# A change to a kernel

A Trainium2 kernel in raw Bass. Each change is traced through the code before it is run; then its result is given, and at the end why.

## The inputs

From the reference program:

~~~python
kernel_name = 'mk_recurrent_d1_jaxref_r2_0768df'
_drawn_inputs = setup_inputs
def setup_inputs(seed: int=0):
    np.random.seed(seed)
    _w = jnp.asarray
    def _L0_attn_setup():
        import jax, jax.numpy as jnp
        import numpy as np
        B, T, D, R = (8, 1024, 1024, 4)
        key = jax.random.key(seed)
        ks = jax.random.split(key, 9)
        u = jax.random.normal(ks[0], (B, T, D), dtype=jnp.float32)
        a = 3.0 + 0.2 * jax.random.uniform(ks[1], (D,), dtype=jnp.float32)
        b = 0.02 * jax.random.normal(ks[2], (D,), dtype=jnp.float32)
        c = 0.02 * jax.random.normal(ks[3], (D,), dtype=jnp.float32)
        d = 0.02 * jax.random.normal(ks[4], (D,), dtype=jnp.float32)
        gate_w = jax.random.normal(ks[5], (D, D), dtype=jnp.float32) / np.float32(np.sqrt(D))
        gate_b = jnp.zeros((D,), dtype=jnp.float32)
        d_lr_u = 0.02 * jax.random.normal(ks[6], (D, R), dtype=jnp.float32)
        d_lr_v = 0.02 * jax.random.normal(ks[7], (R, D), dtype=jnp.float32)
        return {'u': u, 'a': a, 'b': b, 'c': c, 'd': d, 'gate_w': gate_w, 'gate_b': gate_b, 'd_lr_u': d_lr_u, 'd_lr_v': d_lr_v}
    _L0_attn_in = _L0_attn_setup()
    def _L0_ffn_setup():
        import jax, jax.numpy as jnp
        import numpy as np
        TOP_K = 2
        key = jax.random.key(seed)
        ks = jax.random.split(key, 5)
        B, S, D, INTER, E = (4, 1024, 1024, 1024, 8)
        x = jax.random.normal(ks[0], (B, S, D), dtype=jnp.float32)
        w1 = jax.random.normal(ks[1], (INTER, D), dtype=jnp.float32) * (1.0 / np.sqrt(D))
        w3 = jax.random.normal(ks[2], (INTER, INTER), dtype=jnp.float32) * (1.0 / np.sqrt(INTER))
        w2 = jax.random.normal(ks[3], (D, INTER), dtype=jnp.float32) * (1.0 / np.sqrt(INTER))
        wr = jax.random.normal(ks[4], (E, D), dtype=jnp.float32) * (1.0 / np.sqrt(D))
        return {'x': x, 'w1': w1, 'w3': w3, 'w2': w2, 'wr': wr}
    _L0_ffn_in = _L0_ffn_setup()
    _d = {'L0_attn_u': _L0_attn_in['u'], 'L0_attn_a': _L0_attn_in['a'], 'L0_attn_b': _L0_attn_in['b'], 'L0_attn_c': _L0_attn_in['c'], 'L0_attn_d': _L0_attn_in['d'], 'L0_attn_gate_w': _L0_attn_in['gate_w'], 'L0_attn_gate_b': _L0_attn_in['gate_b'], 'L0_attn_d_lr_u': _L0_attn_in['d_lr_u'], 'L0_attn_d_lr_v': _L0_attn_in['d_lr_v'], 'L0_ffn_w1': _L0_ffn_in['w1'], 'L0_ffn_w3': _L0_ffn_in['w3'], 'L0_ffn_w2': _L0_ffn_in['w2'], 'L0_ffn_wr': _L0_ffn_in['wr']}
    _x0 = _d['L0_attn_u']
    _d['L0_attn_u'] = jax.random.normal(jax.random.fold_in(jax.random.key(seed), 1), (4, 1024, 1024), dtype=_x0.dtype)
    del _x0
    return _d
def setup_inputs(seed=0):
    import zlib
    import numpy as np
    out = dict(_drawn_inputs(seed))
    spreads = {'L0_attn_gate_b': (0.0, 0.8)}
    factors = {'L0_attn_a': 8.0,
     'L0_attn_b': 8.0,
     'L0_attn_c': 8.0,
     'L0_attn_gate_w': 4.385,
     'L0_attn_d_lr_u': 8.0,
     'L0_attn_d_lr_v': 8.0,
     'L0_ffn_w1': 7.842,
     'L0_ffn_w3': 2.955,
     'L0_ffn_wr': 8.0}
    for name, (base, spread) in spreads.items():
        noise = np.random.default_rng([zlib.crc32(name.encode()), seed]).standard_normal(out[name].shape)
        drawn = base * np.exp(spread * noise) if base else spread * noise
        out[name] = jnp.asarray(drawn.astype(out[name].dtype))
    for name, factor in factors.items():
        out[name] = (out[name] * factor).astype(out[name].dtype)
    return out
~~~

## The kernel

This version passes the check below. Parts that the changes do not touch are left out, as marked.

~~~python
from contextlib import ExitStack
import concourse.bass as bass
from concourse import mybir
P = 128
D = 1024
KT = D // P
TOK = 4096
SEQ = 1024
UT = 1024
HT = 512
E = 8
RANK = 4
EPS = 1e-5
Q = 32
NQ = P // Q
QC = D // NQ
NU = 4
GATE = 4
L2 = 5
NN = L2 + NU
BATCH = (1, 2, 0, 3)
RAW = 2
SOURCE = {L2: 2, L2 + 1: 3, L2 + 2: 0, L2 + 3: 1}
FOLDED = tuple(n for n in SOURCE if SOURCE[n] < RAW)
JOBS = [(u, r) for u in (2, 3, 0, 1) for r in range(KT)] + [("wr", 0)]
JOBS += [("w1", r) for r in range(KT)]
PLACES = 9
BANKS = 5
# ... lines 29 to 42 left out
PLACE = (
# ... lines 44 to 55 left out
    dict(a=(1, 38), c=(6, 38), h0=(7, 39), l0=(8, 39), b=(4, 40), d=(3, 40), h1=(0, 41), l1=(2, 41), f=(5, ("p", 5)),
         p=(7, 42), h2=(8, 42), h3=(0, 43), h4=(2, 43), h5=(8, 44), h6=(5, 44)),
    dict(a=(0, 45), c=(4, 45), h0=(2, 46), l0=(6, 46), b=(8, 47), d=(1, 47), h1=(5, 48), l1=(3, 48), f=(7, ("p", 6)),
         p=(2, 49), h2=(6, 49), h3=(5, 50), h4=(3, 50), h5=(6, 51), h6=(7, 51)),
    dict(a=(5, 52), c=(8, 52), h0=(3, 53), l0=(4, 53), b=(6, 54), d=(0, 54), h1=(7, 55), l1=(1, 55), f=(2, ("p", 7)),
# ... lines 61 to 66 stand in the diff
        self.seen = {}
    def wait_ge(self, sem, value):
        if value > self.seen.get(id(sem), 0):
            self.seen[id(sem)] = value
            self.eng.wait_ge(sem, value)
def counts(*names):
    return {name: k + 1 for k, name in enumerate(names)}
# ... lines 74 to 89 left out
TILES = [(n, p, j) for n in range(NN) for p in range(7) for j in range(4)]
# ... lines 91 to 93 left out
HI = counts(*((0, i) for i in (2, 4, 5, 6)), *((n, i) for n in range(1, NN) for i in range(7)))
LO = HI
TS = counts(*((0, k) for k in (2, 4, 1)), *((n, k) for n in range(1, NN) for k in (1, 2, 4, 3)))
SS = counts(*((0, k) for k in (1, 2, 4)), *((w, k) for w in (1, 2) for k in (1, 3, 2, 4)))
WH = counts(*((0, p) for p in (4, 2, 5, 6)), *((1, p) for p in range(5)), (2, 0), (1, 5), (2, 1), (1, 6),
            *((2, p) for p in range(2, 7)))
WO = counts(*((0, p) for p in (2, 4, 5, 6)), *((w, p) for w in (1, 2) for p in range(7)))
# ... lines 101 to 107 stand in the diff
PIECES = {"a": 4, "c": 2}
PART = counts(*((b, k) for b in "ac" for k in range(PIECES[b])))
HALVES = (slice(0, 2), slice(2, 4))
def program(nc, x, xT, xa, wB, w11, w1, wr, w2T, small, out):
    loads, loaded = {}, [0] * PLACES
    for n in range(NN):
# ... lines 114 to 121 left out
    for n in range(NN):
# ... lines 123 to 129 left out
    xh_d = nc.dram_tensor("xh_d", (2, 2, P, 4, HT), F32).ap()
    H_d = nc.dram_tensor("H_d", (NU, 2, 2, P, 4, HT), F32).ap()
    sw_d = nc.dram_tensor("sw_d", (E, 1), F32).ap()
    mv_d = nc.dram_tensor("mv_d", (2 * NU, 2, HT), F32).ap()
    with ExitStack() as ctx:
        def sb(name, shape, dt=F32):
            return ctx.enter_context(nc.sbuf_tensor(name, shape, dt))
        def ps(name, shape):
            return ctx.enter_context(nc.psum_tensor(name, shape, F32))
        def sem(name):
            return ctx.enter_context(nc.semaphore(name))
        def both(name):
            with nc.sbuf_tensor(name + "f", [P, 4, HT], F32) as f:
                pass
            return f, sb(name + "r", [P, 4, HT], F32R)
        with nc.sbuf_tensor("w2f", [P, KT, D], F32) as w2f:
# ... lines 146 to 148 left out
        for q in range(PLACES):
            if q == TAIL:
                with nc.sbuf_tensor("tail", [P, 4, HT], F32) as tail:
                    pass
            X.append(both(f"x{q}"))
        s1 = sb("s1", [P, 4, HT])
        u3 = sb("u3", [P, 4, HT])
        rows = sb("rows", [P, 2, D])
        bcs = [sb(f"bc{h}", [P, 2, HT]) for h in range(2)]
# ... lines 158 to 164 stand in the diff
        nm = sb("nm", [P, 1])
        acs = sb("acs", [P, 2 * NU, 2, 4])
        ws = sb("ws", [P, KT])
        wrs = sb("wrs", [P, 1])
        sw = sb("sw", [P, E])
        hb = sb("hb", [P, KT])
        aa = sb("aa", [P, KT])
        us = sb("us", [P, 2, KT])
        um = sb("um", [P, KT])
        prs = sb("prs", [P, RANK])
        rr = sb("rr", [P, RANK])
        de = sb("de", [P, KT])
        ug8 = sb("ug8", [P, KT, E])
        y = sb("y", [P, KT, Q])
        mvs = sb("mvs", [P, Q])
        def w_f(p, part):
            return W[p][part][0][:, :, :]
        def w_r(p, part):
            return W[p][part][1][:, :, :]
        def w_from(w, p):
            return {0: w_f(2, 1), 1: w_f(6, 1), 2: w_f(6, 0)}.get(p, w_f(p, 1)) if w == 0 else w_f(p, 1)
        def piece(buf, c0, m, n):
            return buf[:, c0:c0 + m * n].rearrange("p (m n) -> p m n", n=n)
        Pz = bcs[0][:, :, :].rearrange("p a n -> p (a n)").rearrange("p (t q) -> p t q", q=Q)
        st0 = bcs[1][:, 0, :]
        ones = lg[:, P:2 * P]
        routes = bcs[1][:, :, :].rearrange("p a n -> p (a n)")
        chosen = [piece(routes, c, TOK // P, E) for c in (0, 256)]
        rest = piece(routes, 512, TOK // P, E)
        top = piece(routes, 768, 2, TOK // P)
        g12 = piece(routes, 832, 2, TOK // P)
        dl, th = routes[:, 896:928], routes[:, 928:960]
        tag = routes[:, 960:992]
        Gt, Gi, pr = piece(st0, 128, KT, E), piece(st0, 192, KT, E), piece(st0, 256, KT, RANK)
# ... lines 199 to 206 stand in the diff
        lgp = [ps(f"lgp{i}", [P, HT]) for i in range(2)]
        spare = ps("spare", [P, HT])
        acc = [lgp[1], spare]
        s_row = [sem(f"s_row{i}") for i in range(2)]
# ... lines 211 to 217 stand in the diff
        s_ln = sem("s_ln")
        s_dv = sem("s_dv")
        s_hi = sem("s_hi")
        s_lo = sem("s_lo")
        s_t = sem("s_t")
        s_x0 = {b: [sem(f"s_x0{b}{k}") for k in range(PIECES[b])] for b in "ac"}
        s_w0 = {b: [sem(f"s_w0{b}{k}") for k in range(PIECES[b])] for b in "ac"}
        s_xh0 = sem("s_xh0")
# ... lines 226 to 231 stand in the diff
        s_sd = sem("s_sd")
        s_wq = sem("s_wq")
        s_wz = sem("s_wz")
        s_wh = sem("s_wh")
# ... lines 236 to 251 left out
        s_ph = sem("s_ph")
# ... lines 253 to 264 left out
        s_one = sem("s_one")
# ... lines 266 to 271 left out
        s_x8 = sem("s_x8")
        s_oz = sem("s_oz")
        s_ft = sem("s_ft")
        s_fm = sem("s_fm")
        s_fe = sem("s_fe")
        s_fin = sem("s_fin")
# ... lines 278 to 283 stand in the diff
            on.wait_ge(s_row[q % 2], 16 * (q // 2 + 1))
        def job_done(on, q):
            on.wait_ge(s_st2, q + 1)
        def part(v, b, k):
            m = 4 // PIECES[b]
# ... lines 289 to 293 left out
        def in_group(v, q):
            return v.rearrange("p (j q i) -> p q j i", q=NQ, i=Q)[:, q, :, :]
        def done(g):
            return 4 * (g + 1)
        def vacated(on, n, name):
# ... lines 299 to 308 left out
            elif isinstance(was, tuple):
# ... lines 310 to 313 left out
        def raw_in(on, n, b):
            if n == 0 and b in "ac":
# ... lines 316 to 328 left out
        def w_in(on, w, i):
            if w == 0 and i < 2:
                b = "ac"[i]
                on.wait_ge(s_wo0, PART[(b, PIECES[b] - 1)])
# ... lines 333 to 336 left out
        def part_in(on, b, k):
            on.wait_ge(s_xo0, PART[(b, k)])
            on.wait_ge(s_wo0, PART[(b, k)])
# ... lines 340 to 347 left out
        def c_buf(n, i, j):
            if i == 1 and n >= L2:
# ... lines 350 to 354 left out
            return xf(n, "o")[:, j, :] if n < L2 else xt[:, j, :]
# ... lines 356 to 362 left out
        def c_gone(on, n, i, j):
# ... lines 364 to 372 left out
            else:
                on.wait_ge(s_ph, PH[(n, i)])
# ... lines 375 to 394 left out
        ending = [bank[(NN - 1, 6, j)] for j in range(4)]
        FB = [b for b in range(BANKS) if b not in ending][0]
# ... lines 397 to 401 left out
        def _(eng):
            on = Waits(eng)
            def row(q):
                if q >= 2:
                    job_done(on, q - 2)
                of, r = JOBS[q]
                if of == "wr":
                    src = wr
                elif of == "w1":
                    src = w1[r * P:(r + 1) * P, :]
                else:
                    r0 = BATCH[of] * SEQ + r * P
                    src = x[r0:r0 + P, :]
                eng.dma_start(job_buf(q)[0:E, :] if of == "wr" else job_buf(q), src).then_inc(s_row[q % 2], 16)
            def sums_out():
                job_done(on, JOBS.index(("wr", 0)))
                eng.dma_start(sw_d, wrs[0:E, :]).then_inc(s_sws, 16)
# ... lines 419 to 421 left out
            def first_block(b, k):
                src = xa[k] if b == "a" else part(xT[BATCH[0], 1, 0], b, k)
                eng.dma_start(part(xf(0, b), b, k), src).then_inc(s_x0[b][k], 16)
            def first_weights(b, k):
                src = w11[k] if b == "a" else part(wB[0, 0, 1], b, k)
                eng.dma_start(part(w_from(0, "ac".index(b)), b, k), src).then_inc(s_w0[b][k], 16)
            def weights(w, p, o, k):
                if w:
                    on.wait_ge(s_mm, done(7 * ((GATE, L2)[w - 1] - 1) + p))
# ... lines 431 to 449 left out
            def stats_out(s):
                on.wait_ge(s_mvs, MV[s])
                to = mv_d[s].rearrange("r (t q i) -> q (r t) i", q=NQ, i=Q)
                for q in range(NQ):
                    eng.dma_start(to[q], mvs[Q * q:Q * q + 8, :]).then_inc(s_mvd, 16)
            def stats_back(n, h):
                s = 2 * n + h if n < GATE else 2 * SOURCE[n] + h
                on.wait_ge(s_mvd, 16 * NQ * MV[s])
# ... lines 458 to 475 left out
            def copy(s):
                r0, r1 = max(E, s * P), (s + 1) * P
                eng.dma_start(out[r0:r1, :], x[r0:r1, :]).then_inc(s_cp, 16)
            for b in "ac":
                for k in range(PIECES[b]):
                    first_block(b, k)
                    first_weights(b, k)
# ... lines 483 to 489 left out
            for t in range(4, len(TILES)):
# ... lines 491 to 498 left out
                if n in (GATE, L2) and at == (0, 0):
                    weights(n - 3, 6, 1, 2)
                if GATE <= n < NN - 1:
# ... lines 502 to 504 left out
                late = m > L2
# ... lines 506 to 518 left out
                elif m < NN:
# ... lines 520 to 548 left out
                if n == GATE - 1 and at == (3, 0):
                    sums_back()
                if (n, p, j) in save_at:
                    save(save_at[(n, p, j)])
                if n == NN - 1:
# ... lines 554 to 560 stand in the diff
                            eng.dma_start(w2f[:, 4 * r:4 * r + 4, :],
                                          w2T.rearrange("(k p) n -> p k n", p=P)[:, 4 * r:4 * r + 4, :]).then_inc(s_w2, 16)
                    if at == (3, 2):
                        on.wait_ge(s_oz, 1)
# ... lines 565 to 588 stand in the diff
                count[0] += 1
                ins.then_inc(s_po, 1)
                on.wait_ge(s_po, count[0])
            def deviations(s):
                job_done(on, 4 * MV[s] - 1)
                eng.tensor_scalar(mvu[:, s, 0:4], acs[:, s, 0, :], 1.0 / D, None, ALU.mult)
                link(eng.tensor_scalar(mvu[:, s, 4:8], acs[:, s, 1, :], 1.0 / D, EPS, ALU.mult, ALU.add))
                eng.tensor_tensor(mvu[:, s, 4:8], mvu[:, s, 4:8], mhalf[:, :], ALU.pow).then_inc(s_mv, 1)
            for s in MV:
                deviations(s)
            on.wait_ge(s_ln, LN[(GATE - 1, "d")])
# ... lines 600 to 606 stand in the diff
            count = [0]
            def link(ins):
# ... lines 609 to 615 stand in the diff
                of, r = JOBS[q]
                buf = job_buf(q)
                if of == "w1":
                    eng.activation(buf, buf, ACT.Copy, accum_out=ws[:, r:r + 1]).then_inc(s_st2, 1)
                    return
                if of == "wr":
                    eng.activation(buf[0:E, :], buf[0:E, :], ACT.Copy, accum_out=wrs[0:E, :]).then_inc(s_st2, 1)
                    return
                total, square = (acs[:, 2 * of + r // 4, e, r % 4:r % 4 + 1] for e in range(2))
                link(eng.activation(buf, buf, ACT.Copy, accum_out=total))
                link(eng.activation(nm[:, :], total, ACT.Copy, scale=-1.0 / D))
                eng.activation(buf, buf, ACT.Square, bias=nm[:, 0:1], accum_out=square).then_inc(s_st2, 1)
            def first_block(b, k):
                on.wait_ge(s_x0[b][k], 16)
                eng.activation(part(xr(0, "h" + "01"[b == "c"]), b, k), part(xf(0, b), b, k), ACT.Copy).then_inc(s_xh0, 1)
# ... lines 631 to 636 stand in the diff
                on.wait_ge(s_td, e + 1)
                of = HALVES[e]
                eng.activation(xr(0, "h3")[:, of, :], xf(0, "f")[:, of, :], ACT.Copy).then_inc(s_hq, 1)
            def weights3(e):
                on.wait_ge(s_sd, e + 1)
                of = HALVES[e]
                eng.activation(w_r(3, 0)[:, of, :], w_f(3, 1)[:, of, :], ACT.Copy).then_inc(s_wq, 1)
# ... lines 644 to 646 left out
            def high(n, i):
# ... lines 648 to 652 left out
                eng.activation(xr(n, f"h{i}"), xf(n, x_from(n, i)), ACT.Copy).then_inc(s_hi, 1)
            def weights(w, p):
# ... lines 655 to 660 left out
                eng.activation(w_r(p, 0), w_from(w, p), ACT.Copy).then_inc(s_wh, 1)
            def evict(n, i, j):
                bk = main[bank[(n, i, j)]][:, :]
                if i == 0:
# ... lines 665 to 667 left out
                    eng.activation(s1[:, j, :], bk, ACT.Copy).then_inc(s_pa, 1)
                elif (n, i) == (0, 3):
                    on.wait_ge(s_mm, mm(n, i, j))
                    c_gone(on, 0, 1, j)
                    eng.activation(u3[:, j, :], bk, ACT.Copy).then_inc(s_p3, 1)
                elif i == 1:
                    on.wait_ge(s_mm, mm(n, i, j))
                    if n >= L2:
# ... lines 676 to 681 left out
                    elif n < RAW:
                        eng.activation(c_buf(n, i, j), bk, ACT.Copy).then_inc(s_pa, 1)
# ... lines 684 to 696 left out
                    o, h = OUT_OF[i]
                    eng.dma_start(H_d[n, o, h, :, j, :], c_buf(n, i, j)).then_inc(
                        s_ss[j] if i == 6 else s_sg[j] if i == 4 else s_su[j], 16)
            for k in range(PIECES["a"]):
                first_block("a", k)
# ... lines 702 to 710 stand in the diff
            for e in range(2):
                high3(e)
            for t in range(4, len(TILES)):
                n, p, j = TILES[t]
                at, m = (p, j), n + 1
# ... lines 716 to 740 left out
                if n > L2 and at == (0, 0):
# ... lines 742 to 749 left out
                if at == (0, 0) and n == GATE:
                    on.wait_ge(s_cst, 16)
                    eng.activation(hb[:, :], cst[:, CG:CG + KT], ACT.Copy, scale=0.5).then_inc(s_hb, 1)
                    eng.activation(aa[:, :], cst[:, CA:CA + KT], ACT.Tanh).then_inc(s_hb, 1)
# ... lines 754 to 756 left out
                if at == (1, 1) and n in (GATE, L2):
                    weights(n - 3, 3)
                if at == ((1, 2) if n < L2 else (2, 0)):
                    high(n, 3)
                if at == ((2, 0) if n < L2 else (2, 2)):
                    high(n, 4)
                if at == ((2, 2) if n < L2 else (3, 0)):
                    high(n, 5)
                if at == ((3, 0) if n < L2 else (3, 2)):
# ... lines 766 to 772 left out
                elif m < NN:
                    if at == (5, 0):
                        high(m, 0)
                    if at == (6, 0) and m <= L2:
# ... lines 777 to 782 left out
                if n in (GATE, L2):
# ... lines 784 to 790 left out
                        weights(n - 3, 6)
                if (n, p, j) in job_at:
                    row_sums(job_at[(n, p, j)])
            evict(NN - 1, 6, 3)
# ... lines 795 to 802 stand in the diff
            def three(o, sh, sl_, mh, ml, first, last):
                eng.matmul(o, sh, mh, start=first, stop=False, skip_group_check=True)
# ... lines 805 to 813 stand in the diff
                out_of = [main[bank[(0, 0, j)]][:, :] for j in range(4)]
# ... lines 815 to 822 stand in the diff
                        eng.matmul(out_of[j], wh[:, k, js[j]], xl[:, k, :], start=False, stop=False, skip_group_check=True)
                    on.wait_ge(s_wo0, PART[("a", 0)])
                    for j in range(4):
                        eng.matmul(out_of[j], wl[:, k, js[j]], xh[:, k, :], start=False, stop=False, skip_group_check=True)
                    return
                part_in(on, "a", k)
                for j in range(4):
                    ins = three(out_of[j], wh[:, k, js[j]], wl[:, k, js[j]], xh[:, k, :], xl[:, k, :], False, False)
                    if k == 3:
                        ins.then_inc(s_mm, 1)
            def second_product(k):
                xh, xl = xr(0, "h1"), xr(0, "l1")
                wh, wl = w_r(1, 0), w_r(1, 1)
                part_in(on, "c", k * PIECES["c"] // 4)
                for j in range(4):
                    bank_free(on, 0, 1, j)
                    js = slice(j * P, (j + 1) * P)
                    ins = three(main[bank[(0, 1, j)]][:, :], wh[:, k, js], wl[:, k, js], xh[:, k, :], xl[:, k, :],
                                False, k == 3)
                    if k == 3:
                        ins.then_inc(s_mm, 1)
            def product(n, i, j):
                w = layer_of(n)
                o = main[bank[(n, i, j)]][:, :]
# ... lines 847 to 851 left out
                wh, wl = w_r(i, 0), w_r(i, 1)
                js = slice(j * P, (j + 1) * P)
                begins, ends = (i in [c[e] for c in chains(n)] for e in (0, -1))
                for k in range(4):
# ... lines 856 to 859 left out
                    if n < L2:
                        ins = three(o, wh[:, k, js], wl[:, k, js], xh[:, k, :], xl[:, k, :], first, last)
                    else:
                        ins = three(o, xh[:, k, js], xl[:, k, js], wh[:, k, :], wl[:, k, :], first, last)
                ins.then_inc(s_mm, 1)
            def logits(n, b):
                kh, h = BLK[b]
                on.wait_ge(s_cst, 16)
                raw_in(on, n, b)
                if n and kh == 0:
                    on.wait_ge(s_rt, 2 * n + h - 1)
                for k in range(4):
                    for q in range(NQ):
                        ins = eng.matmul(lgp[h][Q * q:Q * (q + 1), 0:P].rearrange("p (j i) -> p j i", i=Q),
                                         wr32[:, 4 * kh + k, :], in_group(xf(n, b)[:, k, :], q),
                                         start=(kh == 0 and k == 0), stop=(kh == 1 and k == 3))
                ins.then_inc(s_lq, 1)
            def aggregate(n, i, of):
                o, h = OUT_OF[i]
                on.wait_ge(s_pz, 2)
                on.wait_ge(s_rt, 2 * NU)
                u = SOURCE[n]
                for j in of:
                    c_ready(on, n, i, j)
                    for q in range(NQ):
                        ins = eng.matmul(acc[o][Q * q:Q * (q + 1), 0:P].rearrange("p (k i) -> p k i", i=Q),
# ... lines 886 to 898 stand in the diff
            for k in range(4):
                first_product(k)
            for k in range(4):
                second_product(k)
            for t in range(7, len(TILES)):
                n, p, j = TILES[t]
                at = (p, j)
                if (n, p) != (0, 1):
                    product(*tile_of(t))
                if n == 0:
# ... lines 909 to 921 stand in the diff
                    on.wait_ge(s_um, 1)
                    on.wait_ge(s_one, 1)
                    on.wait_ge(s_rt, 2 * NU)
                    eng.matmul(lgp[0][:, 0:RANK], ones, prs[:, :], start=True, stop=True).then_inc(s_at, 1)
# ... lines 926 to 941 stand in the diff
            count = [0]
            def link(ins):
                count[0] += 1
                ins.then_inc(s_dv, 1)
# ... lines 946 to 948 left out
            def stats_turned(s):
                on.wait_ge(s_mv, MV[s])
                on.wait_ge(s_po, 3)
                if MV[s] > 1:
                    on.wait_ge(s_mvd, 16 * NQ * (MV[s] - 1))
                eng.transpose(mvs[:, :], mvu[:, s, :]).then_inc(s_mvs, 1)
            def first_block(b, k):
                on.wait_ge(s_xh0, PART[(b, k)])
                h = "01"[b == "c"]
                tt(part(xr(0, "l" + h), b, k), part(xf(0, b), b, k), part(xr(0, "h" + h), b, k).bitcast(F32),
# ... lines 959 to 964 stand in the diff
            def difference(e):
                for b in "bd":
                    raw_in(on, 0, b)
                of = HALVES[e]
                tt(xf(0, "f")[:, of, :], xf(0, "d")[:, of, :], xf(0, "b")[:, of, :], ALU.subtract).then_inc(s_td, 1)
            def low3(e):
                on.wait_ge(s_hq, e + 1)
                vacated(on, 0, "l3")
                of = HALVES[e]
                tt(xr(0, "l3")[:, of, :], xf(0, "f")[:, of, :], xr(0, "h3")[:, of, :].bitcast(F32),
                   ALU.subtract).then_inc(s_lz, 1)
            def weights_difference(e):
                for s in s_w0["a"]:
                    on.wait_ge(s, 16)
                on.wait_ge(s_wl[5], wloads[(0, 5)])
                of = HALVES[e]
                tt(w_f(3, 1)[:, of, :], w_f(2, 1)[:, of, :], w_f(5, 1)[:, of, :], ALU.subtract).then_inc(s_sd, 1)
            def low_weights3(e):
                on.wait_ge(s_wq, e + 1)
                of = HALVES[e]
                tt(w_r(3, 1)[:, of, :], w_f(3, 1)[:, of, :], w_r(3, 0)[:, of, :].bitcast(F32), ALU.subtract).then_inc(s_wz, 1)
            def normalize(n, b):
# ... lines 987 to 989 left out
                mean, rstd = (bcs[h][:, r, :].unsqueeze(1).to_broadcast([P, 4, HT]) for r in range(2))
                link(tt(xf(n, b), xf(n, b), mean, ALU.subtract))
                tt(xf(n, b), xf(n, b), rstd, ALU.mult).then_inc(s_ln, 1)
            def fold(n, b):
# ... lines 994 to 998 left out
                mean, rstd = bcs[1][:, 0, :], bcs[1][:, 1, :].unsqueeze(1).to_broadcast([P, 4, HT])
                for j in range(4):
                    o = 4 * kh + j
                    ins = eng.scalar_tensor_tensor(v[:, j, :], mean, ws[:, o:o + 1], v[:, j, :], ALU.mult, ALU.subtract)
                link(ins)
# ... lines 1004 to 1021 left out
            def x_sum(n, k):
# ... lines 1023 to 1030 left out
                elif k == 1:
# ... lines 1032 to 1038 left out
                    else:
                        on.wait_ge(s_xo0, PART[("a", 3)])
# ... lines 1041 to 1064 left out
                else:
# ... lines 1066 to 1070 left out
                    else:
                        on.wait_ge(s_xo0, PART[("c", 1)])
# ... lines 1073 to 1077 left out
            def w_sum(w, k):
                def lo_of(p):
                    return w_f(p, 1)
                if k == 1:
# ... lines 1082 to 1085 left out
                    else:
                        for p in (3, 4):
                            on.wait_ge(s_wl[p], wloads[(w, p)])
                        on.wait_ge(s_mm, done(7 * ((GATE, L2)[w - 1] - 1) + 5))
# ... lines 1090 to 1094 left out
                elif k == 2:
# ... lines 1096 to 1098 left out
                    tt(w_from(w, 2), lo_of(5), lo_of(2), ALU.subtract).then_inc(s_s, 1)
                else:
                    on.wait_ge(s_s, SS[(w, 2)])
                    if w == 0:
                        on.wait_ge(s_wo0, PART[("c", 1)])
                    else:
                        on.wait_ge(s_wl[6], wloads[(w, 6)])
                    tt(lo_of(6), lo_of(6), w_from(w, 2), ALU.subtract).then_inc(s_s, 1)
            def low_weights(w, p):
                on.wait_ge(s_wh, WH[(w, p)])
                if p == 2:
                    on.wait_ge(s_s, SS[(w, 4 if w else 2)])
                elif p == 5:
                    on.wait_ge(s_s, SS[(w, 2)])
                elif p == 4:
                    on.wait_ge(s_s, SS[(w, 1)])
                tt(w_r(p, 1), w_from(w, p), w_r(p, 0).bitcast(F32), ALU.subtract).then_inc(s_wo, 1)
            def evict(n, i, j):
                if i < 2 or (n, i) == (0, 3):
                    return
                bk = main[bank[(n, i, j)]][:, :]
# ... lines 1120 to 1124 left out
                elif i == 3:
                    on.wait_ge(s_pv, pv(n, 2, j))
                    if n < L2:
# ... lines 1128 to 1131 left out
                elif i == 4:
                    if n < L2:
                        vacated(on, n, "o")
                    elif n == L2:
# ... lines 1136 to 1151 left out
            def gated(i, j):
# ... lines 1153 to 1158 left out
                first8 = (u3 if i == 1 else xf(GATE, "o"))[:, :, 0:E]
                ins = eng.scalar_tensor_tensor(buf, buf, 1.0, xt[:, k % 4, :], ALU.add, ALU.mult,
                                               accum_out=us[:, h, e:e + 1])
                if h == 0 and j == 3:
                    link(ins)
                    ins = eng.tensor_scalar(ug8[:, 4 * o:4 * o + 4, :], first8, 0.5, None, ALU.mult)
                ins.then_inc(s_gx, 1)
            def logits_turned(c):
# ... lines 1167 to 1170 left out
                eng.tensor_copy(L[:, 4 * c:4 * c + 4, :], flat.rearrange("p (j e) -> p j e", e=Q)[:, :, 0:E]).then_inc(s_rt, 1)
            def logits_normalized():
# ... lines 1173 to 1175 left out
                for s in range(2 * RAW):
                    of = L[:, 4 * s:4 * s + 4, :]
                    mean, rstd = (mvu[:, s, 4 * e:4 * e + 4].unsqueeze(2).to_broadcast([P, 4, E]) for e in range(2))
                    part_ = piece(lg[:, 0:P], 32 * s, 4, E)
                    link(tt(part_, mean, sw[:, :].unsqueeze(1).to_broadcast([P, 4, E]), ALU.mult))
                    link(tt(of, of, part_, ALU.subtract))
                    link(tt(of, of, rstd, ALU.mult))
            def each(v):
                return v.unsqueeze(2).to_broadcast([P, TOK // P, E])
            def two_greatest():
                on.wait_ge(s_rt, 2 * NU)
                on.wait_ge(s_ln, LN[(GATE - 1, "d")])
                number = iota[:, :].unsqueeze(1).to_broadcast([P, TOK // P, E])
                of = L[:, :, :]
                for r in range(2):
                    link(eng.tensor_reduce(top[:, r, :], of, AX.X, ALU.max))
                    link(tt(chosen[r], of, each(top[:, r, :]), ALU.is_equal))
# ... lines 1193 to 1195 left out
                    if r == 0:
                        link(eng.scalar_tensor_tensor(rest, chosen[0], -3.0e38, of, ALU.mult, ALU.add))
                        of = rest
                tt(dl, top[:, 0, :], top[:, 1, :], ALU.subtract).then_inc(s_dl, 1)
            def shares():
# ... lines 1201 to 1206 left out
                tt(Pz[:, :, 0:E], chosen[0], chosen[1], ALU.add).then_inc(s_pz, 1)
            def mean_of_gated():
# ... lines 1209 to 1212 left out
                du = cst[:, CU:CU + KT * RANK].rearrange("p (k r) -> p k r", r=RANK)
                link(tt(pr[:, :, :], du, um[:, :].unsqueeze(2).to_broadcast([P, KT, RANK]), ALU.mult))
                eng.tensor_reduce(prs[:, :], pr[:, :, :].rearrange("p k r -> p r k"), AX.X, ALU.add).then_inc(s_um, 1)
            def attention():
                on.wait_ge(s_at, 1)
                link(eng.tensor_copy(rr[:, :], lgp[0][:, 0:RANK]))
                dv = cst[:, CV:CV + KT * RANK].rearrange("p (k r) -> p k r", r=RANK)
                link(tt(pr[:, :, :], dv, rr[:, :].unsqueeze(1).to_broadcast([P, KT, RANK]), ALU.mult))
                link(eng.tensor_reduce(de[:, :], pr[:, :, :], AX.X, ALU.add))
                link(eng.scalar_tensor_tensor(de[:, :], de[:, :], 1.0 / max(1.0, float(RANK)), cst[:, CD:CD + KT],
# ... lines 1223 to 1225 left out
                for t in range(1, E):
# ... lines 1227 to 1230 left out
                def col(c0):
                    return cst[:, c0:c0 + KT].unsqueeze(2).to_broadcast([P, KT, E])
                y8s = y[:, :, 0:E]
                link(tt(y8s, ug8[:, :, :], col(CB), ALU.mult))
                link(tt(y8s, y8s, Gi[:, :, :], ALU.mult))
                for t in range(1, E):
# ... lines 1237 to 1239 left out
                link(tt(ug8[:, :, :], ug8[:, :, :], de[:, :].unsqueeze(2).to_broadcast([P, KT, E]), ALU.mult))
                link(tt(y8s, y8s, ug8[:, :, :], ALU.add))
                on.wait_ge(s_y, 1)
                eng.transpose(yt[:, :, :].rearrange("p k e -> p (k e)"), y[:, :, :].rearrange("p k e -> p (k e)")).then_inc(s_yt, 1)
            def aggregate_turned(o):
# ... lines 1245 to 1256 stand in the diff
                difference(e)
            for e in range(2):
                low3(e)
            for t in range(4, len(TILES)):
# ... lines 1261 to 1264 left out
                if n == 0:
# ... lines 1266 to 1271 left out
                    if at == (2, 1):
                        low_weights(0, 2)
# ... lines 1274 to 1277 left out
                    if at == (3, 0):
                        low_weights(0, 4)
                    if at == (3, 1):
                        x_sum(0, 1)
                    if at == (3, 2):
                        w_sum(0, 4)
# ... lines 1284 to 1293 stand in the diff
                        low(0, 6)
                    if at == (5, 0):
                        logits_turned(1)
                    if at == (6, 1):
# ... lines 1298 to 1303 left out
                if n == GATE and t - 2 >= 4 * 7 * GATE and tile_of(t - 2)[1] in OUT_OF:
                    gated(*tile_of(t - 2)[1:])
                if n == L2 and at in ((0, 0), (0, 1)):
                    gated(6, 2 + j)
# ... lines 1308 to 1316 stand in the diff
                if n > L2 and at == (0, 1):
                    low(n, 1)
                if at == (0, 1):
                    x_sum(n, 1)
# ... lines 1321 to 1328 left out
                if at == ((1, 3) if n < L2 else (2, 1)):
                    low(n, 3)
                if at == ((2, 1) if n < L2 else (2, 3)):
                    low(n, 4)
                if at == ((2, 3) if n < L2 else (3, 1)):
                    low(n, 5)
                if at == ((3, 1) if n < L2 else (3, 3)):
# ... lines 1336 to 1350 left out
                if m < NN and at == ((5, 3) if m in FOLDED else (5, 2)):
                    low(m, 0)
                if m <= L2 and at == (6, 1):
                    low(m, 1)
                if n in (GATE - 1, GATE):
                    if at == (4, 3):
                        low_weights(m - 3, 0)
                    if at == (5, 1):
                        low_weights(m - 3, 1)
# ... lines 1360 to 1365 left out
                if n in (GATE, L2):
                    if at == (1, 0):
                        w_sum(n - 3, 4)
                        low_weights(n - 3, 2)
                    if at == (1, 2):
                        low_weights(n - 3, 3)
                    if at == (2, 1):
                        low_weights(n - 3, 4)
                    if at == (3, 1):
                        low_weights(n - 3, 5)
                    if at == (4, 2):
                        low_weights(n - 3, 6)
# ... lines 1378 to 1382 left out
                    if at == (2, 1):
                        shares()
                if n == L2:
                    if at == (1, 2):
# ... lines 1387 to 1395 stand in the diff
            on.wait_ge(s_ye, 16 * NQ * NQ)
            link(tt(fin, gate8, y8, ALU.mult))
            tt(fin, fin, x8, ALU.add).then_inc(s_fin, 1)
def kernel(**inputs):
# ... lines 1400 to 1404 left out
    def rows(v):
        return np.ascontiguousarray(v.reshape(KT, P, -1).transpose(1, 0, 2).reshape(P, -1))
    def blocks(w):
        return w.reshape(2, HT, 2, 4, P).transpose(0, 2, 4, 3, 1)
    small = np.concatenate(
        [rows(t["L0_attn_" + n]) for n in ("a", "b", "c", "d", "gate_b", "d_lr_u")]
        + [rows(t["L0_attn_d_lr_v"].T), rows(np.pad(t["L0_ffn_wr"].T, ((0, 0), (0, Q - E))))], axis=1)
    arrays = {
        "x": np.ascontiguousarray(t["L0_attn_u"].reshape(TOK, D)),
        "xT": np.ascontiguousarray(t["L0_attn_u"].reshape(NU, 2, HT, 2, 4, P).transpose(0, 3, 1, 5, 4, 2)),
        "xa": np.ascontiguousarray(t["L0_attn_u"][BATCH[0], :HT, :HT].T.reshape(4, P, HT)),
        "wB": np.ascontiguousarray(np.stack([blocks(t[n]) for n in ("L0_ffn_w1", "L0_attn_gate_w", "L0_ffn_w3")])),
        "w11": np.ascontiguousarray(t["L0_ffn_w1"][:HT, :HT].T.reshape(4, P, HT)),
# ... lines 1418 to 1423 left out
    out = nc.dram_tensor("out", (TOK, D), F32, kind="ExternalOutput").ap()
# ... lines 1425 to 1427 left out
~~~

## The check

Each version is built for the chip and then run in the instruction-level simulator with its race detector on. The run must end, and the outputs must be finite and agree with the reference within bounds. A version can fail by a data race, a semaphore race, a deadlock, NaN or inf, wrong values, a read of memory that it has not written, or a refusal by the build. The simulator fills memory that was never written with NaN and refuses most reads of bytes that still belong to an earlier tile. The race detector takes semaphore waits and drains, with what follows from them, as order. Queue order serves between TensorE's matmuls and transposes, except in the row-tile case below; on another engine it does not order a compute instruction's write after an earlier compute instruction's read, whatever the distance. It also counts as data races, when nothing orders them, two engines on one PSUM bank and 32-partition quadrant, reads included; two matmuls from different row tiles of one tiling mode into one bank and quadrant; and two Pool instructions in which different Q7 cores both read or both write the same 16 partitions, the cores being counted from each operand's start partition. A wait on an engine's compute instruction covers its earlier compute instructions. Most reads of SBUF or PSUM bytes last written under another tensor's name are refused, padding included.

## Change 1, to the kernel above

~~~diff
--- before.py
+++ after.py
@@ -61,6 +61,7 @@
          p=(3, 56), h2=(4, 56), h3=(7, 57), h4=(1, 57), h5=(4, 58), h6=(2, 58)),
 )
 TAIL, TAIL_AFTER = 7, 59
+ROW_OF = tuple(Q * q + (0 if q % 2 else Q - E) for q in range(NQ))
 class Waits:
     def __init__(self, eng):
         self.eng = eng
@@ -101,7 +102,7 @@
 LN = counts(*((n, b) for n in range(RAW, GATE) for b in "acbd"))
 LQ = counts(*((n, b) for n in range(GATE) for b in "acbd"))
 FOLD = counts(*((n, b) for n in FOLDED for b in "acbd"))
-PH = counts(*((n, i) for n in range(L2, NN) for i in (1, 4, 5, 6)))
+PH = counts(*((n, i) for n in range(L2, NN - 1) for i in (1, 4, 5, 6)), *((NN - 1, i) for i in (4, 5, 1, 6)))
 GX = counts(*((i, j) for i in OUT_OF for j in range(4)))
 MV = counts(*(2 * u + h for u in (2, 3, 0, 1) for h in range(2)))
 BACK = (counts(*range(RAW, GATE)), counts(*range(RAW, GATE), *((n, h) for n in FOLDED for h in range(2))))
@@ -158,7 +159,6 @@
         cst = sb("cst", [P, CN])
         L = sb("L", [P, TOK // P, E])
         lg = sb("lg", [P, KT * Q])
-        ident = sb("ident", [P, P])
         mhalf = sb("mhalf", [P, 4])
         iota = sb("iota", [P, E])
         mvu = sb("mvu", [P, 2 * NU, Q])
@@ -199,8 +199,8 @@
         xt = rows[:, :, :].rearrange("p a n -> p (a n)").rearrange("p (t n) -> p t n", n=HT)
         wr32 = cst[:, CW:CW + KT * Q].rearrange("p (k e) -> p k e", e=Q)
         tb = tail[:, :, :].rearrange("p a n -> p (a n)")
-        o32 = tb[:, 0:KT * Q].rearrange("p (k e) -> p k e", e=Q)
-        y8, x8, fin = tb[:, 256:512], tb[:, 512:768], tb[:, 768:1024]
+        o32 = tb[:, Q:Q + KT * Q].rearrange("p (k e) -> p k e", e=Q)
+        y8, x8, fin = tb[:, 512:768], tb[:, 768:1024], tb[:, 1024:1280]
         gate8 = u3[:, 0, 0:QC]
         yt = lg[:, 0:KT * Q].rearrange("p (k e) -> p k e", e=Q)
         main = [ps(f"main{i}", [P, HT]) for i in range(BANKS)]
@@ -211,7 +211,6 @@
         s_pl = [sem(f"s_pl{i}") for i in range(PLACES)]
         s_wl = [sem(f"s_wl{i}") for i in range(7)]
         s_cst = sem("s_cst")
-        s_id = sem("s_id")
         s_po = sem("s_po")
         s_pz = sem("s_pz")
         s_xs = [sem(f"s_xs{b}") for b in "acbd"]
@@ -226,6 +225,7 @@
         s_xo0 = sem("s_xo0")
         s_wh0 = sem("s_wh0")
         s_wo0 = sem("s_wo0")
+        s_wc = sem("s_wc")
         s_td = sem("s_td")
         s_hq = sem("s_hq")
         s_lz = sem("s_lz")
@@ -278,6 +278,7 @@
         s_cp = sem("s_cp")
         s_out = sem("s_out")
         rows8 = [slice(Q * q, Q * q + E) for q in range(NQ)]
+        last8 = [slice(r, r + E) for r in ROW_OF]
         def job_buf(q):
             return rows[:, q % 2, :]
         def job_loaded(on, q):
@@ -554,7 +555,7 @@
                     if at == (3, 0):
                         on.wait_ge(s_oz, 1)
                         for q in range(NQ):
-                            eng.dma_start(x8[rows8[q], :], x[0:E, q * QC:(q + 1) * QC]).then_inc(s_x8, 16)
+                            eng.dma_start(x8[last8[q], :], x[0:E, q * QC:(q + 1) * QC]).then_inc(s_x8, 16)
                     if at == (3, 1):
                         on.wait_ge(s_mm, done(7 * (NN - 1) + 1))
                         for r in range(2):
@@ -565,24 +566,19 @@
                         on.wait_ge(s_yt, 1)
                         for q in range(NQ):
                             for g in range(NQ):
-                                eng.dma_start(y8[rows8[q], :].rearrange("e (k c) -> e k c", c=P)[:, :, Q * g:Q * (g + 1)],
+                                eng.dma_start(y8[last8[q], :].rearrange("e (k c) -> e k c", c=P)[:, :, Q * g:Q * (g + 1)],
                                               yt[rows8[g], 2 * q:2 * q + 2, :]).then_inc(s_ye, 16)
             on.wait_ge(s_fin, 1)
-            for q in range(NQ // 2):
-                eng.dma_start(out[0:E, q * QC:(q + 1) * QC], fin[rows8[q], :]).then_inc(s_out, 16)
+            eng.dma_start(out[0:E, 0:2 * QC].rearrange("e (q c) -> q e c", c=QC),
+                          fin[ROW_OF[0]:ROW_OF[0] + 2 * E, :]).then_inc(s_out, 16)
             on.wait_ge(s_cp, 16 * (TOK // P))
-            on.wait_ge(s_out, 16 * NQ)
+            on.wait_ge(s_out, 16 * 2)
         @block.gpsimd
         def _(eng):
             on = Waits(eng)
-            eng.memset(ident[:, :], 0.0).then_inc(s_po, 1)
             eng.memset(mhalf[:, :], -0.5).then_inc(s_po, 1)
-            on.wait_ge(s_po, 2)
-            eng.affine_select(out=ident[:, :], in_=ident[:, :], compare_op=ALU.not_equal, fill=1.0,
-                              base=0, pattern=[[-1, P]], channel_multiplier=1).then_inc(s_id, 1)
             eng.iota(iota[:, :], pattern=[[-1, E]], base=E, channel_multiplier=0,
-                     allow_small_or_imprecise_dtypes=True).then_inc(s_id, 1)
-            eng.memset(ones, 1.0).then_inc(s_one, 1)
+                     allow_small_or_imprecise_dtypes=True).then_inc(s_po, 1)
             eng.memset(mvu[:, :, 8:Q], 0.0).then_inc(s_po, 1)
             count = [3]
             def link(ins):
@@ -600,7 +596,7 @@
             eng.memset(Pz, 0.0).then_inc(s_pz, 1)
             eng.memset(y[:, :, E:Q], 0.0).then_inc(s_y, 1)
             on.wait_ge(s_mm, done(TAIL_AFTER))
-            eng.memset(tb[:, 0:D], 0.0).then_inc(s_oz, 1)
+            eng.memset(tb[:, 0:D + QC], 0.0).then_inc(s_oz, 1)
         @block.scalar
         def _(eng):
             on = Waits(eng)
@@ -609,7 +605,7 @@
                 count[0] += 1
                 ins.then_inc(s_ac, 1)
                 on.wait_ge(s_ac, count[0])
-            on.wait_ge(s_po, 2)
+            on.wait_ge(s_po, 1)
             eng.activation(nm[:, :], mhalf[:, 0:1], ACT.Silu)
             def row_sums(q):
                 job_loaded(on, q)
@@ -631,6 +627,10 @@
             def first_weights(b, k):
                 p = "ac".index(b)
                 on.wait_ge(s_w0[b][k], 16)
+                if (b, k) == ("a", 0):
+                    eng.activation(w_r(0, 0)[:, 0, 0:2 * P], w_from(0, 0)[:, 0, 0:2 * P], ACT.Copy).then_inc(s_wc, 1)
+                    eng.activation(w_r(0, 0)[:, 0, 2 * P:HT], w_from(0, 0)[:, 0, 2 * P:HT], ACT.Copy).then_inc(s_wh0, 1)
+                    return
                 eng.activation(part(w_r(p, 0), b, k), part(w_from(0, p), b, k), ACT.Copy).then_inc(s_wh0, 1)
             def high3(e):
                 vacated(on, 0, "h3")
@@ -702,9 +702,9 @@
                 first_weights("a", k)
             first_block("c", 0)
             first_weights("c", 0)
+            first_block("c", 1)
             for j in range(4):
                 evict(0, 0, j)
-            first_block("c", 1)
             first_weights("c", 1)
             for e in range(2):
                 weights3(e)
@@ -795,8 +795,8 @@
             on.wait_ge(s_fm, 1)
             eng.activation(gate8, main[FB][:, 0:QC], ACT.Silu).then_inc(s_fe, 1)
             on.wait_ge(s_fin, 1)
-            for q in range(NQ // 2, NQ):
-                eng.dma_start(out[0:E, q * QC:(q + 1) * QC], fin[rows8[q], :]).then_inc(s_out, 16)
+            eng.dma_start(out[0:E, 2 * QC:4 * QC].rearrange("e (q c) -> q e c", c=QC),
+                          fin[ROW_OF[2]:ROW_OF[2] + 2 * E, :]).then_inc(s_out, 16)
         @block.tensor
         def _(eng):
             on = Waits(eng)
@@ -805,9 +805,9 @@
                 eng.matmul(o, sh, ml, start=False, stop=False, skip_group_check=True)
                 return eng.matmul(o, sl_, mh, start=False, stop=last, skip_group_check=True)
             def warm(idle, times):
-                on.wait_ge(s_id, 1)
+                on.wait_ge(s_one, 1)
                 for q in range(times):
-                    eng.transpose(idle[:, q % 4 * P:(q % 4 + 1) * P], ident[:, :], ident[:, :])
+                    eng.matmul(idle[:, q % 4 * P:(q % 4 + 1) * P], ones, ones, start=True, stop=True)
             def first_product(k):
                 xh, xl = xr(0, "h0"), xr(0, "l0")
                 wh, wl = w_r(0, 0), w_r(0, 1)
@@ -815,8 +815,11 @@
                 js = [slice(j * P, (j + 1) * P) for j in range(4)]
                 if k == 0:
                     on.wait_ge(s_xh0, PART[("a", 0)])
-                    on.wait_ge(s_wh0, PART[("a", 0)])
                     for j in range(4):
+                        if j < 2:
+                            on.wait_ge(s_wc, 1)
+                        else:
+                            on.wait_ge(s_wh0, PART[("a", 0)])
                         eng.matmul(out_of[j], wh[:, k, js[j]], xh[:, k, :], start=True, stop=False, skip_group_check=True)
                     on.wait_ge(s_xo0, PART[("a", 0)])
                     for j in range(4):
@@ -886,13 +889,14 @@
                                          Pz[:, 8 * u + 4 * h + j, :], in_group(c_buf(n, i, j), q),
                                          start=(n == L2 and h == 0 and j == 0), stop=(n == NN - 1 and h == 1 and j == 3))
                 return ins
-            def last_product(r, of):
+            def last_product(o):
                 on.wait_ge(s_w2, 32)
-                on.wait_ge(s_ft, 1 + r // 2)
+                on.wait_ge(s_ft, 2 - o)
                 on.wait_ge(s_pv, pv(*fb_user[FB]))
-                for k in of:
+                for k in range(4 * o, 4 * o + 4):
                     for q in range(NQ):
-                        ins = eng.matmul(main[FB][Q * q:Q * (q + 1), 0:QC], o32[:, k, :], w2f[:, k, q * QC:(q + 1) * QC],
+                        c = Q * (k + 1) - (ROW_OF[q] - Q * q)
+                        ins = eng.matmul(main[FB][Q * q:Q * (q + 1), 0:QC], tb[:, c:c + Q], w2f[:, k, q * QC:(q + 1) * QC],
                                          start=(k == 4), stop=(k == 3))
                 return ins
             warm(spare, 18)
@@ -909,13 +913,7 @@
                     if at == (1, 3):
                         for b in "acbd":
                             logits(0, b)
-                if n == 1 and at == (0, 1):
-                    logits(1, "a")
-                    logits(1, "c")
-                if n == 1 and at == (1, 1):
-                    logits(1, "b")
-                    logits(1, "d")
-                if n in (2, 3) and at == (0, 3):
+                if n in (1, 2, 3) and at == (0, 3):
                     for b in "acbd":
                         logits(n, b)
                 if n == L2 and at == (3, 2):
@@ -926,16 +924,10 @@
                 if n > L2 and at == (0, 1):
                     for i in (1, 4, 5, 6):
                         aggregate(n - 1, i, range(4)).then_inc(s_ph, 1)
-                if n == NN - 1 and at == (5, 1):
-                    for i in (1, 4):
-                        aggregate(n, i, range(4)).then_inc(s_ph, 1)
-                if n == NN - 1 and at == (6, 1):
-                    aggregate(n, 5, range(4)).then_inc(s_ph, 1)
-            aggregate(NN - 1, 6, range(3))
-            last_product(0, (4, 5))
-            aggregate(NN - 1, 6, range(3, 4)).then_inc(s_ph, 1)
-            last_product(1, (6, 7))
-            last_product(2, range(4)).then_inc(s_fm, 1)
+            for i in (4, 5, 1, 6):
+                aggregate(NN - 1, i, range(4)).then_inc(s_ph, 1)
+            last_product(1)
+            last_product(0).then_inc(s_fm, 1)
         @block.vector
         def _(eng):
             on = Waits(eng)
@@ -959,6 +951,8 @@
                    ALU.subtract).then_inc(s_xo0, 1)
             def first_weights(b, k):
                 on.wait_ge(s_wh0, PART[(b, k)])
+                if (b, k) == ("a", 0):
+                    on.wait_ge(s_wc, 1)
                 p = "ac".index(b)
                 tt(part(w_r(p, 1), b, k), part(w_from(0, p), b, k), part(w_r(p, 0), b, k).bitcast(F32),
                    ALU.subtract).then_inc(s_wo0, 1)
@@ -1245,12 +1239,16 @@
                 on.wait_ge(s_ph, PH[(NN - 1, 5 if o else 6)])
                 on.wait_ge(s_oz, 1)
                 eng.transpose(o32[:, 4 * o:4 * o + 4, :].rearrange("p k e -> p (k e)"), acc[o][:, 0:P]).then_inc(s_ft, 1)
-            for b in "ac":
-                for k in range(PIECES[b]):
-                    first_block(b, k)
-                    first_weights(b, k)
-            for e in range(2):
-                weights_difference(e)
+            eng.memset(ones, 1.0).then_inc(s_one, 1)
+            for k in range(PIECES["a"]):
+                first_block("a", k)
+                first_weights("a", k)
+            first_block("c", 0)
+            first_weights("c", 0)
+            first_block("c", 1)
+            weights_difference(0)
+            first_weights("c", 1)
+            weights_difference(1)
             for e in range(2):
                 low_weights3(e)
             for e in range(2):
@@ -1284,10 +1282,10 @@
                     if at == (3, 3):
                         low(0, 5)
                     if at == (4, 0):
+                        low_weights(0, 5)
                         for q in range(4):
                             upper(q)
                         logits_turned(0)
-                        low_weights(0, 5)
                     if at == (4, 2):
                         low_weights(0, 6)
                     if at == (4, 3):
@@ -1308,9 +1306,9 @@
                 if n == GATE - 1 and at == (4, 1):
                     logits_normalized()
                 if n in (1, 2, 3):
-                    if at == ((2, 0) if n == 1 else (1, 3)):
+                    if at == (1, 3):
                         logits_turned(2 * n)
-                    if at == ((4, 0) if n == 1 else (3, 0)):
+                    if at == (3, 0):
                         logits_turned(2 * n + 1)
                 if n in FOLDED and at == (0, 0):
                     fold(n, "d")
@@ -1387,9 +1385,8 @@
                         mean_of_gated()
                     if at == (5, 2):
                         attention()
-                if n == NN - 1 and at == (6, 2):
-                    aggregate_turned(1)
             evict(NN - 1, 6, 3)
+            aggregate_turned(1)
             aggregate_turned(0)
             on.wait_ge(s_x8, 16 * NQ)
             on.wait_ge(s_fe, 1)
~~~

### Trace

**Step 1. The hunks in order.**
- `ROW_OF` is added: 24, 32, 88, 96.
- `PH` reorders the last block to 4, 5, 1, 6.
- `ident` and `s_id` go. `warm` multiplies `ones` instead.
- `o32` moves to `tb[:, 32:288]`, and `y8`, `x8`, `fin` move to columns 512 to 1280.
- `s_wc` and `last8` are added.
- Sync: the x8 and y8 DMAs use `last8`. The output goes out as one DMA per queue, and the `s_out` wait becomes 32.
- Pool: `s_po` now counts mhalf, iota, mvu. `ones` moves to Vector. The `tb` memset widens to 1280 columns.
- Scalar: waits `s_po` 1, splits the first weight copy, moves `first_block("c", 1)` before the evictions, and issues one output DMA.
- Tensor: `warm`, `first_product(0)`, `last_product` with shifted windows, logits of n = 1 at (0,3), and the last aggregates all at the end.
- Vector: opening order, an `s_wc` wait, `low_weights(0, 5)` earlier, `logits_turned` places, and `aggregate_turned(1)` after the last eviction.

**Step 2. Pool counts.** `count = [3]` must equal the plain increments of `s_po`. These are mhalf, iota, mvu, so three. `stats_turned` waits 3, which covers mvu. Scalar reads `mhalf` after `s_po` 1, and mhalf is the first increment. The count fits.

**Step 3. Who writes `ones`?** Vector now does `eng.memset(ones, 1.0).then_inc(s_one, 1)` first. `warm` waits `s_one` 1 before `eng.matmul(idle..., ones, ones, ...)`. Operands are fp32 in SBUF and the output is 128 columns of PSUM, so this is legal. The later rank matmul also waits `s_one`. `logits_normalized` writes only `lg[:, 0:P]`, disjoint from `ones`.

**Step 4. Split weight copy.** Scalar writes columns 0 to 255 with `s_wc`, then 256 to 511 with `s_wh0` (count 1). Tensor uses `s_wc` for j = 0, 1 (columns 0 to 255) and `s_wh0` 1 for j = 2, 3. Vector waits both before `first_weights("a", 0)`. Later `PART` values are unchanged, since `s_wh0` still gets one increment for that piece. Every reader is covered.

**Step 5. Opening order: could it deadlock?** Vector's `first_block("c", 1)` needs Scalar's copy, which now precedes `evict(0, 0, j)`. Those evictions need only the first product, hence the "a" pieces, which Vector issues first. `weights_difference(0)` waits on loads. `first_weights("c", 1)` then waits for Scalar after the evictions. No cycle is visible.

**Step 6. Logits of n = 1.** All four blocks now go at (0,3) in order a, c, b, d, which is the order of `LQ`. The turns move to (1,3) and (3,0), after the products in issue order. `raw_in` and the loading lines are partly left out, so the placing of b and d cannot be fully checked.

**Step 7. Last aggregates.** Order 4, 5, 1, 6 matches `PH`. `aggregate_turned(1)` waits `PH[(NN - 1, 5)]`, after i = 4 and 5, and reads `acc[1]` = `spare`; later aggregates write `lgp[1]`, another bank, provided 4 and 5 belong to o = 1 as the `5 if o else 6` wait suggests (`OUT_OF` is left out). `gate8` overlays `u3`, but its Silu waits `s_fm`, after all the aggregates.

**Step 8. Shifted windows: are the values right?** `c = Q * (k + 1) - (ROW_OF[q] - Q * q)`.
- Odd q: c = 32(k+1), exactly block k of `o32`.
- Even q: c = 32(k+1) − 24. For k = 0 the window is columns 8 to 39: 24 zeros from the memset, then the first 8 of block 0.
- Even q, k = 5: the window is 168 to 199. Columns 168 to 191 are columns 8 to 31 of block 4, then block 5's first 8.
- Even q, k = 7: columns 232 to 263, spanning blocks 6 and 7.

Columns 8 to 31 of a block come from the zero columns of `Pz`, so the result lands in rows 24 to 31 of the quadrant as intended.

**Step 9. Are those windows ordered against the transposes?** `last_product(1)` starts with k = 4. For q = 0 and 2, c = 160 − 24 = 136 and the stationary operand is `tb[:, 136:168]`. Block 3 of `o32` sits at 32 + 96 = 128 to 160, so columns 136 to 159 belong to block 3.

Who writes block 3? `aggregate_turned(0)` writes `o32[:, 0:4, :]`, columns 32 to 160, on Vector. `last_product(1)` waits `on.wait_ge(s_ft, 2 - o)` = 1, which is met by `aggregate_turned(1)` alone. Its other waits, `s_w2` 32 and `pv(*fb_user[FB])`, concern the weights and an earlier eviction.

In the other direction, `aggregate_turned(0)` waits `PH[(NN - 1, 6)]` and `s_oz`. The last `s_ph` increment comes from `aggregate(NN - 1, 6)`, which Tensor issues before `last_product(1)`. It therefore covers nothing in `last_product(1)`.

Tensor's read of columns 136 to 159 and Vector's write of 32 to 160 are thus unordered. Both bytes before and after are zeros (the memset, then zero padding), so the numbers would survive, but the accesses conflict. The old code read only whole blocks, each behind its own `s_ft`.

The opposite crossing, k = 0 to 3 with o = 0, is covered by `s_ft` 2: windows for k = 3 end at 160.

**Step 10. Output DMAs.** `fin[24:40]` and `fin[88:104]` hold q = 0, 1 and q = 2, 3. The destination is viewed (2, 8, 256) and the source (16, 256): equal in count and order, unequal in rank. Whether the builder takes that is unseen. Two DMAs give `s_out` 32, matching the wait.

**Step 11. Tail space.** `tb` has 2048 columns; 1280 are cleared behind `s_oz`. x8 and the transposes wait `s_oz`. Unfilled rows of y8 and x8 read as zero.

**Step 12. Weighing.** The overlap in step 9 lacks any wait on every schedule, and lies at the end of the run. A refusal of the output DMA's ranks would come earlier but is only possible. Equal bytes do not order accesses. The forecast is a data race between Vector's `aggregate_turned(0)` and Tensor's `last_product(1)` at k = 4.

Verdict before the run: it fails with a data race (chance of passing: 9 in 100).

### Result

The version failed with a data race.

~~~text
RaceCondition: Single-core race (core 0)
WRITE(tail) without proper synchronization with prior op READ(tail) which is PE instruction #3558, but this WRITE is only synchronized with PE instructions through #3555.
Prior Instruction I-5366 :  PE Matmult out=[dt.float32@main3_set+32768:[[512, 32], [1, 256]]] in=[dt.float32@w2f_set+4608:[[8192, 128], [1, 256]], dt.float32@tail_set+136:[[2048, 128], [1, 32]]] start_tensor_calc=True stop_tensor_calc=False tile_size=(128, 32) tile_position=(0, 64) 
Current Instruction I-6601 : DVE StreamTranspose wait:S[s_ph]>=16 out=[dt.float32@tail_set+32:[[2048, 128], [1, 128]]] in=[dt.float32@lgp1_set:[[512, 128], [1, 128]]]  update:S[s_ft]++1
~~~

## Trying a fix

Step 9 found it: `tail_set+136`, 32 wide, is the k = 4 window; `w2f_set+4608` makes #3558 q = 2. #3555 closes the aggregates behind `s_ph` 16. Moving k = 4 behind the existing `s_ft` 2 wait orders q = 0 too.

~~~diff
--- before.py
+++ after.py
@@ -894,9 +894,9 @@
                 on.wait_ge(s_ft, 2 - o)
                 on.wait_ge(s_pv, pv(*fb_user[FB]))
-                for k in range(4 * o, 4 * o + 4):
+                for k in ((5, 6, 7) if o else (4, 0, 1, 2, 3)):
                     for q in range(NQ):
                         c = Q * (k + 1) - (ROW_OF[q] - Q * q)
                         ins = eng.matmul(main[FB][Q * q:Q * (q + 1), 0:QC], tb[:, c:c + Q], w2f[:, k, q * QC:(q + 1) * QC],
-                                         start=(k == 4), stop=(k == 3))
+                                         start=(k == 5), stop=(k == 3))
                 return ins
             warm(spare, 18)
~~~

Before `s_ft` 2 only k = 5 to 7 run; their lowest column is 168, above the transpose's 32 to 159. All windows touching block 3 follow `s_ft` 2. Each quadrant's group now opens at k = 5 and still closes at k = 3, where `s_fm` rises. The eight terms and all counts stay. A later fault around `fin` or the joined output DMAs could still appear; that is the main remaining risk. Chance of passing: 88 in 100.

The patched version passed the check.

The run confirms that opening with k = 5 and taking k = 4 after `s_ft` 2 clears the race; the patched version was not run on a chip. This cures the fault. It gives up the overlap of k = 4 with `aggregate_turned(0)`, for odd q too, whose windows stay inside block 4. The layout of `o32` could be mended instead: columns 288 to 511 of `tb` are cleared and unused. The joined output DMAs passed as well.

## Why change 1 failed

A write needs an order, by semaphores or drains and what follows from them, after an earlier read of the same bytes on another engine, whatever the values; the check states this. Before the change each matmul read only its own whole block, and the first four blocks were read behind `s_ft` 2, so no read of `last_product` came before the transpose that wrote its bytes.

On a chip the values would likely survive: the memset left those columns zero, and the padding columns of `Pz` make the transpose write zeros there again.

The trace in hindsight. Step 9 decided it, and it holds: it found the window that crosses into block 3, the `s_ft` wait before the read, which `aggregate_turned(1)` alone meets, and the increment of `s_ph` that comes too early to cover that read.

Step 3 is false in "`logits_normalized` writes only `lg[:, 0:P]`": it also writes `L` through `of`. The finding does not depend on this.

Step 10's doubt about unequal ranks is settled for build and simulator, since the patched version keeps those DMAs. Step 6 rested on left-out lines of `raw_in`; the patched version keeps that placing of the logits and passed. Step 7 inferred `OUT_OF`, which is left out; the message does not show it either, but the patched version keeps the order of the aggregates and passed.

To carry over. When an operand window is shifted so that it reaches into a neighbouring block, check that semaphore waits or drains, and what follows from them, also order the read against the neighbour's writer on another engine, even where the bytes written are equal.
